# A change to a kernel

A Trainium2 kernel in raw Bass. Each change is traced through the code before it is run; then its result is given, and at the end why.

## The inputs

From the reference program:

~~~python
kernel_name = 'mk_prb_d2_jaxref_r8_7497d0'
~~~

The reference program's inputs, by name, type and shape:

~~~text
L0_attn_x: float32 [1, 2048, 128]
L0_attn_wq: float32 [1024, 128]
L0_attn_w_kv_down: float32 [64, 128]
L0_attn_w_k_up: float32 [1024, 64]
L0_attn_w_v_up: float32 [1024, 64]
L0_attn_wo: float32 [128, 1024]
L0_ffn_weight: float32 [128, 128]
L0_ffn_ln_gamma: float32 [128]
L0_ffn_ln_beta: float32 [128]
L1_attn_q_weight: float32 [128, 16, 8]
L1_attn_v_weight: float32 [128, 16, 8]
L1_attn_out_w: float32 [128, 128]
L1_attn_out_b: float32 [128]
L1_ffn_cn_w1: float32 [128, 128]
L1_ffn_cn_b1: float32 [128]
L1_ffn_cn_w2: float32 [128, 64]
L1_ffn_cn_b2: float32 [64]
L1_ffn_cn_w3: float32 [64, 32]
L1_ffn_cn_b3: float32 [32]
L1_ffn_cn_w4: float32 [32, 1]
L1_ffn_cn_b4: float32 [1]
L1_ffn_gc_w1: float32 [128, 64]
L1_ffn_gc_b1: float32 [64]
L1_ffn_gc_w2: float32 [64, 32]
L1_ffn_gc_b2: float32 [32]
L1_ffn_gc_w3: float32 [32, 1]
L1_ffn_gc_b3: float32 [1]
L1_ffn_adaptive_range: float32 [1]
~~~

## The kernel

This version passes the check below. Parts that the changes do not touch are left out, as marked.

~~~python
from contextlib import ExitStack
import concourse.bass as bass
from concourse import mybir
F32 = mybir.dt.float32
BF16 = mybir.dt.bfloat16
F16 = mybir.dt.float16
I32 = mybir.dt.int32
ALU = mybir.AluOpType
ACT = mybir.ActivationFunctionType
AX = mybir.AxisListType
P = 128
S = 2048
D = 128
H = 16
HD = 64
L = 64
PAIRS = H // 2
CH = 512
NCH = S // CH
NT = S // P
UNITS = sum((4 * c + 4) // 2 for c in range(NCH))
LAG = 3
WORK_BANKS = 3
POOL_UNITS = (26, 28, 32, 34, 36)
HIGH_LAG = 3
WCOLS = (PAIRS + 1) * P
PBUF = 4
RA_BUFS = 4
MSHIFT = 2048.0
SUM_SCALE = 32.0
TWIST_SIGNS = (1.0, -1.0, -1.0, 1.0)
NEG = -1.0e30
LN_EPS, FFN_EPS, EPS, QB = 1e-5, 1e-3, 1e-5, 128.0
CYCLES = 3
UNIT = [(c, k) for c in range(NCH) for k in range(0, 4 * c + 4, 2)]
CHUNK_END = {u: c for u, (c, k) in enumerate(UNIT) if k == 4 * c + 2}
PIECES = [(t, k, min(CH, (t + 1) * P - k)) for t in range(NT) for k in range(0, (t + 1) * P, CH)]
MAXES = len(PIECES)
PER_SLOT = 2
AHEAD = 13
ROPES = 2 * NCH
SUM_LAG, OUT_LAG = 3, 4
SLOTS = 2 * UNITS
START = 5
ROPE_SLOTS = tuple(1 + 5 * k // 2 for k in range(ROPES))
SWAPPED_PER_PAIR = 64 * ROPES // RA_BUFS
ROTATE_LAG = 1
CHUNK_MAXED = {max(p for p, (t, _, _) in enumerate(PIECES) if t // 4 == c): c for c in range(NCH)}
def rope_of_slot(w, lag):
    ahead, at = divmod(w - lag, SLOTS)
    return (ROPE_SLOTS.index(at), ahead + 1) if w >= lag and at in ROPE_SLOTS else None
def works_of_slot(w, more):
    def pieces(w):
        e, p = divmod((w + AHEAD) * PER_SLOT, MAXES)
        return [(e, p + j) for j in range(PER_SLOT)] if e < 2 or more else []
    first, second, last = [], [], []
    for e, p in pieces(w - 1):
        if p in CHUNK_MAXED:
            first.append(("mrow", CHUNK_MAXED[p], e))
    for (e, p), place in zip(pieces(w), (first, second)):
        place.append(("max", p, e))
    if more and rope_of_slot(w, 0):
        k, pairs = rope_of_slot(w, 0)
        second.append(("rope", k, 2 * pairs))
    for lag, kind in ((SUM_LAG, "sum"), (OUT_LAG, "out")):
        e, u = divmod(w - lag, UNITS)
        if e >= 0 and (e < 2 or more) and u in CHUNK_END:
            (last if kind == "sum" else first).append((kind, CHUNK_END[u], e))
    return first, second, last
def plan(slots, first, more):
    n, uses = first, {}
    for w in slots:
        uses[w] = []
        for place in works_of_slot(w, more):
            uses[w].append([(*use, n + j) for j, use in enumerate(place)])
            n += len(place)
    return uses
def in_order(uses):
    return [use for w in uses for place in uses[w] for use in place]
PROLOGUE = [("rope", r) for r in range(2 * ROPES)]
for _p in range(AHEAD * PER_SLOT):
    PROLOGUE += [("max", _p)] + ([("mrow", CHUNK_MAXED[_p])] if _p in CHUNK_MAXED else [])
POOL_LOWS = [{g - UNITS * e for g in POOL_UNITS if g // UNITS == e} for e in range(2)]
def pool_units(g):
    return g // SLOTS * len(POOL_UNITS) + sum(p < g % SLOTS for p in POOL_UNITS)
BODY = plan(range(START, SLOTS + START), 0, True)
LAST = plan(range(START, SLOTS + START), 0, False)
BEFORE = len(PROLOGUE) + len(in_order(plan(range(START), 0, True)))
FIRST = (len(in_order(BODY)) - BEFORE) % WORK_BANKS
PEELED = plan(range(START), FIRST + len(PROLOGUE), True)
FFN_AFTER = (13, 15, 17, 19)
SCORES_AFTER = 21
PIECES_BEFORE = (START + AHEAD) * PER_SLOT
ROWS_BEFORE = sum(kind == "mrow" for kind, *_ in PROLOGUE + in_order(PEELED))
def build(nc, x, wqT, wkT, wv, woT, mats, cols, rows, cosT, sinT, out):
    with ExitStack() as ctx:
        def sb(name, shape, dt=F32):
            return ctx.enter_context(nc.sbuf_tensor(name, shape, dt))
        def ps(name, shape):
            return ctx.enter_context(nc.psum_tensor(name, shape, F32))
        def sem(name):
            return ctx.enter_context(nc.semaphore(name))
        ST = ps("ST", [P, 3, CH])
        WK = ps("WK", [P, WORK_BANKS, CH])
        OU = ps("OU", [P, CH])
        RS = ps("RS", [P, CH])
        X = sb("X", [P, NT, D])
        XN = sb("XN", [P, NT, D])
        ACC = sb("ACC", [P, NT, D])
        XNT = sb("XNT", [P, S])
        XH = sb("XH", [P, S], F16)
        XL = sb("XL", [P, S], F16)
        LT = sb("LT", [P, S], F16)
        LS = sb("LS", [P, NT, 2, L], F16)
        COS = sb("COS", [P, S])
        SIN = sb("SIN", [P, S])
        WQH = sb("WQH", [P, WCOLS], F16)
        WQL = sb("WQL", [P, WCOLS], F16)
        WKH = sb("WKH", [P, WCOLS], F16)
        WKL = sb("WKL", [P, WCOLS], F16)
        GGH = sb("GGH", [P, H * D], F16)
        GGL = sb("GGL", [P, H * D], BF16)
        MA = sb("MA", [P, mats.shape[1]])
        CO = sb("CO", [P, cols.shape[1]])
        RW = sb("RW", [1, rows.shape[1]])
        QS = sb("QS", [P, 2, S], F16)
        QM = sb("QM", [HD + 1, 2, S], F16)
        KK = sb("KK", [P, 2, S], F16)
        KL = sb("KL", [HD + 1, 2, S], F16)
        SG = sb("SG", [P, 4, S], F16)
        PR = sb("PR", [P, PBUF, 2, CH])
        PL = sb("PL", [P, PBUF, 2, CH], F16)
        SUMS = sb("SUMS", [P, 2, 2, CH])
        SUMH = sb("SUMH", [P, 2, 2, CH], F16)
        SUML = sb("SUML", [P, 2, 2, CH], BF16)
        RL = sb("RL", [P, 2, 4])
        MP = sb("MP", [P, NT, 4])
        NM = sb("NM", [P, NT])
        MM = sb("MM", [P, 2, 4], F16)
        MT = sb("MT", [4, 2, P], F16)
        ST6 = sb("ST6", [P, NT, 6])
        MV = sb("MV", [P, NT, 2])
        SD = sb("SD", [P, NT])
        RD = sb("RD", [P, NT])
        RD2 = sb("RD2", [P, NT])
        AM = sb("AM", [P, 6])
        AMG = sb("AMG", [P, 6])
        EX = sb("EX", [P, 6])
        IV = sb("IV", [P, 6])
        SC = sb("SC", [P, 8])
        TC = sb("TC", [P, 16])
        ONE = sb("ONE", [P, 32], BF16)
        IDB = sb("IDB", [P, P], BF16)
        IDH = sb("IDH", [P, P], F16)
        MK = sb("MK", [P, 2, P], BF16)
        SEL = sb("SEL", [P, 1])
        SELB = sb("SELB", [P, 1], BF16)
        EPSC = sb("EPSC", [P, 2])
        WT = sb("WT", [P, 2 * D])
        M1 = sb("M1", [P, 2, D])
        RAW = PR[:, :, :, :].rearrange("p b j n -> p (b j n)")
        WQ = RAW[:, 0:WCOLS]
        WKU = RAW[:, WCOLS:2 * WCOLS]
        WV = SUMS[0:HD, :, :, :].rearrange("p b s n -> p (b s n)").rearrange("p (h a l) -> p h a l", h=H, a=2)
        WO = PL[0:HD, :, :, :].bitcast(F32).rearrange("p b j n -> p (b j n)").rearrange("p (h m) -> p h m", h=H)
        Z = XN
        ZT = XNT
        RA = XN[:, :, :].rearrange("p (b t) d -> p b (t d)", b=RA_BUFS)
        RB = XNT[:, :].rearrange("p (b j n) -> p b j n", b=2, j=2)
        RB0 = ACC[:, :, :].rearrange("p (b j t) d -> p b j (t d)", b=2, j=2)
        RSW = X[:, :, :].rearrange("p (b t) d -> p b (t d)", b=RA_BUFS)
        TW = SG[:, 0:2, :].bitcast(F32).rearrange("p a n -> p (a n)")
        H1 = PR[:, :, 0, :]
        H2 = PR[:, 0:2, 1, :]
        S0 = XN[:, :, :].rearrange("p (c t) d -> p c (t d)", c=NCH)
        H3 = PR[:, 2, 1, :]
        TH = PL[:, :, :, :].bitcast(F32).rearrange("p b j n -> p b (j n)")
        B4 = (ST[:, 0, :], ST[:, 1, :], ST[:, 2, :], WK[:, 2, :])
        LATS_BANKS = (OU, RS)
        GG_BANKS = (ST[:, 0, :], ST[:, 1, :], ST[:, 2, :], OU[:, :])
        ZT_BANKS = (RS[:, :], ST[:, 0, :], ST[:, 1, :], ST[:, 2, :])
        FFN_BANKS = (OU[:, :], RS[:, :], OU[:, :], RS[:, :])
        NB = (WK[:, 0, :], WK[:, 1, :], OU[:, :], RS[:, :])
        PH = PR[:, :, :, :].bitcast(BF16).rearrange("p b j (n two) -> p b j n two", two=2)[:, :, :, :, 1]
        def mat(n, rows_=P, cols_=D):
            return MA[0:rows_, n * D:n * D + cols_]
        (IDENT, WD2, W_FFN, MASK_QK, MASK_KQ, Q1, Q1T, V1, WO1T, BLK,
         CW1, CW2, CW3, CW4, GW1, GW2, GW3) = range(17)
        (C_B1, C_B2, C_B3, C_B4, G_B1, G_B2, G_B3, AR, SIGN, GAMMA, BETA) = range(11)
        x_in, w_in, m_in = sem("x_in"), sem("w_in"), sem("m_in")
        t_in, g_in = sem("t_in"), sem("g_in")
        dve = sem("dve_chain")
        pool = sem("pool_chain")
        var_ready, std_ready = sem("var_ready"), sem("std_ready")
        xn_ready, xnt_ready, xt_copied = sem("xn_ready"), sem("xnt_ready"), sem("xt_copied")
        split_ready, am_ready, amg_ready = sem("split_ready"), sem("am_ready"), sem("amg_ready")
        iv_ready, wd_ready, w0_high, w0_ready = sem("iv_ready"), sem("wd_ready"), sem("w0_high"), sem("w0_ready")
        latt_ready, latt_high, latt_used = sem("latt_ready"), sem("latt_high"), sem("latt_used")
        lats_ready, lats_high, lats_used = sem("lats_ready"), sem("lats_high"), sem("lats_used")
        gg_ready, gg_scale, gg_high, gg_used = sem("gg_ready"), sem("gg_scale"), sem("gg_high"), sem("gg_used")
        w_scaled, w_high, w_low = sem("w_scaled"), sem("w_high"), sem("w_low")
        const_ready, kl_ready = sem("const_ready"), sem("kl_ready")
        rd2_ready, z_scaled = sem("rd2_ready"), sem("z_scaled")
        z_ready, zt_ready, zt_copied = sem("z_ready"), sem("zt_ready"), sem("zt_copied")
        zmax_ready, zmaxg_ready, wf_ready = sem("zmax_ready"), sem("zmaxg_ready"), sem("wf_ready")
        ffn_ready = sem("ffn_ready")
        rope_ready, max_ready, mrow_ready = sem("rope_ready"), sem("max_ready"), sem("mrow_ready")
        sum_ready, out_ready = sem("sum_ready"), sem("out_ready")
        rope_copied, rope_product, rope_summed = sem("rope_copied"), sem("rope_product"), sem("rope_summed")
        halves_swapped = [sem(f"halves_swapped{b}") for b in range(RA_BUFS)]
        high_ready, low_ready = sem("high_ready"), sem("low_ready")
        stacked = [sem("slot0_stacked"), sem("slot1_stacked")]
        stacked_low = [sem("slot0_low_stacked"), sem("slot1_low_stacked")]
        piece_done, mneg_ready, mparts_ready = sem("piece_done"), sem("mneg_ready"), sem("mparts_ready")
        mt_copied, mrow_stacked = sem("mt_copied"), [sem("mrow_stacked0"), sem("mrow_stacked1")]
        scores_ready, probs_ready = sem("scores_ready"), sem("probs_ready")
        low_probs, low_probs_pool = sem("low_probs"), sem("low_probs_pool")
        ou_copied, rs_copied, sums_high, sums_low = sem("ou_copied"), sem("rs_copied"), sem("sums_high"), sem("sums_low")
        unit_summed = sem("unit_summed")
        rl_ready, acc_ready = sem("rl_ready"), sem("acc_ready")
        x1_stats, x1_std, x1n, x1t, x1t_copied = (sem("x1_stats"), sem("x1_std"), sem("x1n"), sem("x1t"),
                                                  sem("x1t_copied"))
        m1_ready, m1_copied = sem("m1_ready"), sem("m1_copied")
        gc_mm, gc_act, gc_done = sem("gc_mm"), sem("gc_act"), sem("gc_done")
        layer1, layer2, layer3, layer4 = sem("layer1"), sem("layer2"), sem("layer3"), sem("layer4")
        h1_ready, h2_ready, h3_ready, th_ready = sem("h1_ready"), sem("h2_ready"), sem("h3_ready"), sem("th_ready")
        s0_ready = sem("s0_ready")
        swapped_in, cn_out = [sem(f"swapped_in{c}") for c in range(NCH)], sem("cn_out")
        y_ready, y_done, stored = sem("y_ready"), sem("y_done"), sem("stored")
        block = ctx.enter_context(nc.Block())
        def first_blocks(w):
            return w[:, :].rearrange("p (b n) -> p b n", n=P)[:, ::PAIRS, :]
        def bank_of(n):
            return n % WORK_BANKS
        def scores_bank(w, j):
            return (2 * (w % SLOTS) + j - 2 * START) % (2 * SLOTS) % 3
        def bank_read(kind, a, e, i, back=0):
            if kind == "rope":
                return rope_copied, i * ROPES + ((e // 2 - 1 - back) * ROPES + a + 1)
            if kind == "max":
                return piece_done, i * (2 * MAXES) + ((e - 2 * back) * MAXES + a + 1)
            chunks = (e - 2 * back) * NCH + a + 1
            if kind == "mrow":
                return mt_copied, i * (2 * NCH) + chunks
            return (rl_ready, i * (2 * NCH) + chunks) if kind == "sum" else (acc_ready, i * (2 * NCH) + (chunks + NCH))
        @block.sync
        def _(sp):
# ... lines 248 to 259 left out
            def stack_q(slot, i, pair_):
                n = pair_ * (2 * NCH)
                q0 = slot * HD
                sp.wait_ge(high_ready, i * (2 * NCH) + (n + NCH))
                sp.wait_ge(low_ready, i * (2 * NCH) + (n + NCH))
                if pair_:
                    sp.wait_ge(scores_ready, 2 * (i * SLOTS + (slot + 1) * UNITS))
                sp.dma_start(QS[0:HD, slot, :], SG[q0:q0 + HD, 0, :]).then_inc(stacked[slot], 16)
                sp.dma_start(QS[HD:P, slot, :], SG[q0:q0 + HD, 1, :]).then_inc(stacked[slot], 16)
            def stack_k(slot, i, pair_):
                n, q0 = pair_ * (2 * NCH), slot * HD
                sp.wait_ge(high_ready, i * (2 * NCH) + (n + 2 * NCH))
                sp.dma_start(KK[0:HD, slot, :], SG[q0:q0 + HD, 2, :]).then_inc(stacked[slot], 16)
                sp.dma_start(KK[HD:P, slot, :], SG[q0:q0 + HD, 2, :]).then_inc(stacked[slot], 16)
                sp.dma_start(QM[0:HD, slot, :], SG[q0:q0 + HD, 0, :]).then_inc(stacked_low[slot], 16)
                sp.wait_ge(low_ready, i * (2 * NCH) + (n + 2 * NCH))
                sp.dma_start(KL[0:HD, slot, :], SG[q0:q0 + HD, 3, :]).then_inc(stacked_low[slot], 16)
            def mrow(i, e, c):
                sp.wait_ge(mt_copied, i * (2 * NCH) + e * NCH + c + 1)
                sp.dma_start(QM[HD:HD + 1, e % 2, c * CH:(c + 1) * CH], MT[:, c % 2, :]).then_inc(mrow_stacked[c % 2], 16)
# ... lines 280 to 284 left out
            mrow(0, 0, 2)
            def swap(i, k, pairs=1):
                sp.wait_ge(rope_copied, i * ROPES + ((pairs - 1) * ROPES + k + 1))
                b = k % RA_BUFS
                for q in range(4):
                    to, of = q * (HD // 2), (q ^ 1) * (HD // 2)
                    sp.dma_start(RSW[to:to + HD // 2, b, :], RA[of:of + HD // 2, b, :]).then_inc(halves_swapped[b], 16)
            def pair(i, more):
                for (e, c), swaps in (((0, 3), (2,)), ((1, 0), (3,)), ((1, 1), (4, 5))):
                    for k in swaps if more else ():
                        swap(i, k)
                    mrow(i, e, c)
                if more:
                    swap(i, 6)
                    swap(i, 7)
                    stack_q(0, i, 1)
                mrow(i, 1, 2)
                if more:
                    stack_k(0, i, 1)
                for e, c in ((1, 3),) + (((2, 0), (2, 1)) if more else ()):
                    mrow(i, e, c)
                if more:
                    stack_q(1, i, 1)
                    stack_k(1, i, 1)
                    mrow(i, 2, 2)
                    swap(i, 0, 2)
                    swap(i, 1, 2)
# ... lines 312 to 333 left out
        def _(pe):
            def tile_T(src_tile, c, copied, n):
                bank = B4[c]
                for t in range(4):
                    mm = pe.transpose(bank[:, t * P:(t + 1) * P], src_tile(4 * c + t), mat(IDENT))
                mm.then_inc(n, 1)
# ... lines 340 to 350 left out
            def latent_by_token():
                pe.wait_ge(m1_copied, 3)
                for g in range(2):
                    for t in range(8):
                        mm = pe.matmul(LATS_BANKS[g][:, t * L:(t + 1) * L],
                                       XNT[:, (8 * g + t) * P:(8 * g + t + 1) * P], WT[:, 0:L],
                                       start=True, stop=True, skip_group_check=True)
                    mm.then_inc(lats_ready, 1)
            def latent_to_model():
                pe.wait_ge(g_in, 48)
                for h in range(H):
                    if h % 4 == 0:
                        pe.wait_ge(zt_copied, min(h // 4 + 2, NCH))
                    mm = pe.matmul(GG_BANKS[h // 4][:, h % 4 * D:(h % 4 + 1) * D],
                                   WV[:, h, :, :].rearrange("d a l -> d (a l)"), WO[:, h, :],
                                   start=True, stop=True, skip_group_check=True)
                    if h % 4 == 3:
                        mm.then_inc(gg_ready, 1)
            def ffn_transposes():
                pe.wait_ge(z_scaled, 1)
                pe.wait_ge(lats_used, 2)
                pe.wait_ge(latt_used, NCH)
                for c in range(NCH):
                    for t in range(4):
                        mm = pe.transpose(ZT_BANKS[c][:, t * P:(t + 1) * P], Z[:, 4 * c + t, :], mat(IDENT))
                    mm.then_inc(zt_ready, 1)
            def ffn(c):
                pe.wait_ge(wf_ready, 1)
                pe.wait_ge(gg_used, 4)
                pe.wait_ge(z_ready, 1)
                if c >= 2:
                    pe.wait_ge(acc_ready, c - 1)
                for t in range(4):
                    mm = pe.matmul(FFN_BANKS[c][:, t * P:(t + 1) * P],
                                   ZT[:, (4 * c + t) * P:(4 * c + t + 1) * P], WT[:, P:2 * P],
                                   start=True, stop=True, skip_group_check=True)
                mm.then_inc(ffn_ready, 1)
# ... lines 388 to 390 left out
                def w(t):
                    return t[:, block_ * P:block_ * P + P] if isinstance(block_, int) else t[:, bass.ds(block_ * P, P)]
# ... lines 393 to 400 left out
            def max_piece(p, n, slot):
                t, k, w = PIECES[p]
                bank = WK[:, bank_of(n), 0:w]
                diagonal = k + w == (t + 1) * P
                mm = pe.matmul(bank, QS[:, slot, t * P:(t + 1) * P], KK[:, slot, k:k + w],
                               start=True, stop=not diagonal)
                if diagonal:
                    mm = pe.matmul(WK[:, bank_of(n), w - P:w], IDB[:, :], MK[:, 0, :], start=False, stop=True)
                mm.then_inc(max_ready, 1)
            def mrow(c, n, chunks):
                pe.wait_ge(mparts_ready, chunks + 1)
                pe.transpose(WK[:, bank_of(n), :].bitcast(F16)[0:4, 0:P], MM[:, c % 2, :], IDH[:, :])\
                    .then_inc(mrow_ready, 1)
# ... lines 414 to 429 left out
            def values(g, chunks):
                c, k0 = UNIT[g % UNITS]
                new = k0 == 0 and g > 0
                if new:
                    pe.wait_ge(ou_copied, chunks)
# ... lines 435 to 444 left out
                for j in range(2):
                    row = 0 if c == 0 else 64 * j
                    for part, src in enumerate((PH, PL)):
                        mm = pe.matmul(RS[row + 32 * part:row + 32 * part + 32, n0[j]:CH], ONE[:, :],
                                       src[:, b, j, n0[j]:CH], start=(k0 == 0 and (j == 0 or c > 0)),
                                       stop=(k0 == 4 * c + 2), skip_group_check=True)
                mm.then_inc(unit_summed, 1)
            def sums(e, c, n):
                rows_ = HD if c == 0 else P
                for t in range(4):
                    for part in (SUMH, SUML):
                        mm = pe.matmul(WK[:, bank_of(n), t:t + 1], part[0:rows_, c % 2, 1, t * P:(t + 1) * P],
                                       SELB[0:rows_, :], start=part is SUMH, stop=part is SUML, skip_group_check=True)
                mm.then_inc(sum_ready, 1)
            def outs(e, c, n, i):
                at = bass.ds(i * (2 * D) + e * D, D) if not isinstance(i, int) else slice((2 * i + e) * D, (2 * i + e + 1) * D)
                for t in range(4):
                    o, ts = WK[:, bank_of(n), t * P:(t + 1) * P], slice(t * P, (t + 1) * P)
                    pe.matmul(o, SUMH[:, c % 2, 0, ts], GGH[:, at], start=True, stop=False, skip_group_check=True)
                    pe.matmul(o, SUMH[:, c % 2, 0, ts], GGL[:, at], start=False, stop=False, skip_group_check=True)
                    mm = pe.matmul(o, SUML[:, c % 2, 0, ts], GGH[:, at], start=False, stop=True, skip_group_check=True)
                mm.then_inc(out_ready, 1)
            def pair(i, slots, more, before=None):
                units = i * SLOTS
                used = list(before or [])
                def work(kind, a, e, n):
                    if len(used) < WORK_BANKS:
                        was = [use for use in in_order(BODY) if bank_of(use[3]) == bank_of(n)][-1]
                        pe.wait_ge(*bank_read(*was[:3], i, back=1))
                        pe.wait_ge(piece_done, i * (2 * MAXES) + PIECES_BEFORE)
                        pe.wait_ge(mt_copied, i * (2 * NCH) + ROWS_BEFORE)
                    else:
                        was, b, f = used[-WORK_BANKS][:3]
                        pe.wait_ge(*((rope_product, b + 1) if f is None else bank_read(was, b, f, i)))
                    used.append((kind, a, e))
                    if kind == "rope":
                        rope(a // NCH, a % NCH, n, i + e // 2)
                    elif kind == "mrow":
                        mrow(a, n, i * (2 * NCH) + e * NCH + a)
                    elif kind == "max":
                        if a == 0:
                            pe.wait_ge(stacked[e % 2], i * 64 + 64 * (e // 2 + 1))
                        max_piece(a, n, e % 2)
                    elif kind == "sum":
                        pe.wait_ge(sums_low, i * (2 * NCH) + e * NCH + a + 1)
                        sums(e, a, n)
                    else:
                        outs(e, a, n, i)
                for w, (first, second, last) in slots.items():
                    g = w + LAG
                    made = g < SLOTS or more
                    for use in first:
                        work(*use)
                    if made:
                        c, k0 = UNIT[g % UNITS]
                        if k0 == 0:
                            if c == 0:
                                pe.wait_ge(stacked_low[g // UNITS % 2], i * 32 + 32 * (g // SLOTS) + 32)
                            pe.wait_ge(mrow_stacked[c % 2], i * 64 + 32 * (g // UNITS) + 16 * (c // 2) + 16)
                        scores(g, 0, units)
                    for use in second:
                        work(*use)
                    if made:
                        scores(g, 1, units)
                    if w < SLOTS or more:
                        (e, u) = divmod(w, UNITS)
                        c, k0 = UNIT[u]
                        if u in POOL_LOWS[e % 2]:
                            pe.wait_ge(low_probs_pool, i * len(POOL_UNITS) + pool_units(w) + 1)
                        else:
                            pe.wait_ge(low_probs, i * (SLOTS - len(POOL_UNITS)) + w - pool_units(w) + 1)
                        values(w, i * (2 * NCH) + e * NCH + c)
                    for use in last:
                        work(*use)
            pe.wait_ge(const_ready, 1)
            for n, (kind, a) in enumerate(PROLOGUE):
# ... lines 521 to 523 left out
                if kind == "rope":
# ... lines 525 to 533 left out
                    if a == 2 * NCH - 1:
                        latent_by_token()
                    if a == 2 * ROPES - 1:
                        ffn_transposes()
                        latent_to_model()
# ... lines 539 to 566 left out
            def layer_1(n):
                cs = slice(n % NCH * CH, (n % NCH + 1) * CH)
                if n < NCH:
                    pe.wait_ge(x1t_copied, n + 1)
                else:
                    pe.wait_ge(cn_out, n - NCH + 1)
                pe.matmul(NB[n % NCH], mat(CW1), (XNT if n < NCH else COS)[:, cs], start=True, stop=True)\
                    .then_inc(layer1, 1)
            def layer_2(cyc, p):
                pe.wait_ge(h1_ready, cyc * NCH + 2 * p + 2)
                for j in range(2):
                    mm = pe.matmul(NB[2 * p][64 * j:64 * j + 64, :], mat(CW2, P, 64), H1[:, 2 * p + j, :],
                                   start=True, stop=True, skip_group_check=True)
                mm.then_inc(layer2, 1)
            def layer_3(cyc):
                pe.wait_ge(h2_ready, 2 * cyc + 2)
                for c in range(NCH):
                    rows_ = slice(64 * (c % 2), 64 * (c % 2) + 64)
                    mm = pe.matmul(NB[1][32 * c:32 * c + 32, :], MA[rows_, CW3 * D:CW3 * D + 32], H2[rows_, c // 2, :],
                                   start=True, stop=True, skip_group_check=True)
                mm.then_inc(layer3, 1)
            def layer_4(cyc, c):
                pe.wait_ge(h3_ready, cyc + 1)
                rows_ = slice(32 * c, 32 * c + 32)
                pe.matmul(NB[c], MA[rows_, CW4 * D:(CW4 + 1) * D], H3[rows_, :], start=True, stop=True)\
                    .then_inc(layer4, 1)
            def attention(c):
                for t in range(4):
                    o = B4[c][:, t * P:(t + 1) * P]
                    pe.matmul(o, XNT[:, (4 * c + t) * P:(4 * c + t + 1) * P], M1[:, 0, :], start=t == 0, stop=False,
                              skip_group_check=True)
                    pe.matmul(o, RW[:, D:2 * D], RW[:, 0:D], start=False, stop=False, skip_group_check=True)
            def plus(part, c, ready):
                pe.wait_ge(ready, (CYCLES - 1) * NCH + c + 1)
                for t in range(4):
                    mm = pe.matmul(B4[c][:, t * P:(t + 1) * P], part[:, c, t * P:(t + 1) * P], mat(IDENT),
                                   start=False, stop=part is TH, skip_group_check=True)
                return mm
            def transposed(c):
                pe.wait_ge(x1n, 4 * c + 4)
                tile_T(lambda t: XN[:, t, :], c, None, x1t)
# ... lines 608 to 651 left out
        def _(v):
            chain = [0]
            def link(ins):
                chain[0] += 1
                ins.then_inc(dve, 1)
                v.wait_ge(dve, chain[0])
# ... lines 658 to 690 left out
            def powers_of_two(a, b):
                link(v.tensor_scalar(AMG[:, a:b], AMG[:, a:b], 1e-30, None, ALU.max))
                link(v.tensor_scalar(EX[:, a:b].bitcast(I32), AMG[:, a:b].bitcast(I32), 0x7F800000, None,
                                     ALU.bitwise_and))
                return v.reciprocal(IV[:, a:b], EX[:, a:b])
# ... lines 696 to 717 left out
            def z_part_1():
                v.wait_ge(zt_copied, NCH)
                v.tensor_reduce(AM[:, 0:1], ZT[:, :], AX.X, ALU.max, apply_absolute_value=True)\
                    .then_inc(zmax_ready, 1)
            def z_part_2():
                v.wait_ge(zmaxg_ready, 1)
                link(v.reciprocal(SC[:, 2:3], AMG[:, 0:1]))
                link(v.tensor_scalar(SC[:, 2:3], SC[:, 2:3], QB, None, ALU.mult))
                link(v.tensor_scalar(ZT[:, :], ZT[:, :], SC[:, 2:3], QB - EPS, ALU.mult, ALU.min))
                v.tensor_scalar(ZT[:, :], ZT[:, :], EPS - QB, None, ALU.max).then_inc(z_ready, 1)
            def other_weights():
                v.wait_ge(g_in, 48)
                v.tensor_reduce(AM[0:HD, 3:4], WV[:, :, 0, :], AX.XY, ALU.max, apply_absolute_value=True)
                v.tensor_reduce(AM[0:HD, 4:5], WO[:, :, :], AX.XY, ALU.max, apply_absolute_value=True)
                v.tensor_reduce(AM[:, 5:6], mat(W_FFN), AX.X, ALU.add, apply_absolute_value=True).then_inc(am_ready, 1)
# ... lines 733 to 746 left out
            def gg_lows():
                for q in range(4):
                    at = slice(q * CH, (q + 1) * CH)
                    v.wait_ge(gg_high, q + 1)
                    v.scalar_tensor_tensor(out=GGL[:, at], in0=GG_BANKS[q], scalar=SC[:, 6:7], in1=GGH[:, at],
                                           op0=ALU.mult, op1=ALU.subtract).then_inc(gg_used, 1)
            def add_ffn(c):
                if c == 0:
                    v.wait_ge(low_ready, 2 * NCH)
                v.wait_ge(ffn_ready, c + 1)
                v.scalar_tensor_tensor(out=ACC[:, 4 * c:4 * c + 4, :].rearrange("p t d -> p (t d)"),
                                       in0=FFN_BANKS[c], scalar=SC[:, 5:6],
                                       in1=X[:, 4 * c:4 * c + 4, :].rearrange("p t d -> p (t d)"),
                                       op0=ALU.mult, op1=ALU.add).then_inc(acc_ready, 1)
            v.wait_ge(t_in, 32)
            between = {2: z_part_2, 5: scales, 9: gg_lows}
            def max_of(p, n, h):
                t, k, w = PIECES[p]
                v.wait_ge(max_ready, h * MAXES + p + 1)
                v.tensor_reduce(MP[:, t, k // CH:k // CH + 1], WK[:, bank_of(n), 0:w], AX.X, ALU.max)\
                    .then_inc(piece_done, 1)
            def mneg(c, i, e):
                chunks = i * (2 * NCH) + e * NCH + c
                v.wait_ge(piece_done, (i * (2 * MAXES) + e * MAXES) + max(p for p, d in CHUNK_MAXED.items() if d == c) + 1)
                best = MP[:, 4 * c:4 * c + 4, 0]
                if c:
                    v.tensor_reduce(NM[:, 4 * c:4 * c + 4], MP[:, 4 * c:4 * c + 4, 0:c + 1], AX.X, ALU.max)\
                        .then_inc(mneg_ready, 1)
                    best = NM[:, 4 * c:4 * c + 4]
                    v.wait_ge(mneg_ready, i * (2 * NCH - 2) + e * (NCH - 1) + c)
                if not (isinstance(i, int) and i == 0 and e == 0 and c < 2):
                    v.wait_ge(mrow_ready, chunks - 1)
                v.tensor_scalar(MM[:, c % 2, :], best, -1.0 / MSHIFT, None, ALU.mult).then_inc(mparts_ready, 1)
            def mrow_copy(c, n, chunks):
                v.wait_ge(mrow_ready, chunks + 1)
                v.tensor_copy(MT[:, c % 2, :], WK[:, bank_of(n), :].bitcast(F16)[0:4, 0:P]).then_inc(mt_copied, 1)
            def low_of(g, units):
                c, k0 = UNIT[g % UNITS]
                b = g % PBUF
                v.wait_ge(probs_ready, 2 * (units + g + 1))
                if k0 < 4 * c:
                    last = v.tensor_tensor(PL[:, b, :, :], PR[:, b, :, :], PH[:, b, :, :], ALU.subtract)
                else:
                    for j in range(2):
                        n0 = (k0 + j - 4 * c) * P
                        last = v.tensor_tensor(PL[:, b, j, n0:CH], PR[:, b, j, n0:CH], PH[:, b, j, n0:CH],
                                               ALU.subtract)
                last.then_inc(low_probs, 1)
            def recip(c, n, chunks):
                v.wait_ge(sum_ready, chunks + 1)
                v.reciprocal(RL[:, c % 2, :], WK[:, bank_of(n), 0:4]).then_inc(rl_ready, 1)
            def add_out(c, n, chunks):
                v.wait_ge(out_ready, chunks + 1)
                v.wait_ge(rl_ready, chunks + 1)
                v.wait_ge(acc_ready, chunks + NCH)
                for t in range(4):
                    a = ACC[:, 4 * c + t, :]
                    last = v.scalar_tensor_tensor(out=a, in0=WK[:, bank_of(n), t * P:(t + 1) * P],
                                                  scalar=RL[:, c % 2, t:t + 1], in1=a,
                                                  op0=ALU.mult, op1=ALU.add)
                last.then_inc(acc_ready, 1)
            def works(uses, i):
                for kind, a, e, n in uses:
                    h = i * 2 + e
                    chunks = i * (2 * NCH) + e * NCH + a
                    if kind == "max":
                        t, k, _ = PIECES[a]
                        if k == 0 and t % 4 == 0:
                            v.wait_ge(mparts_ready, i * (2 * NCH) + e * NCH + t // 4)
                        max_of(a, n, h)
# ... lines 817 to 825 left out
            def stats(c):
                v.wait_ge(acc_ready, (H - 1) * NCH + c + 1 + NCH)
                for t in range(4 * c, 4 * c + 4):
                    last = v.bn_stats(ST6[:, t, :], ACC[:, t, :])
                link(last)
                for t in range(4 * c, 4 * c + 4):
                    last = v.bn_aggr(MV[:, t, :], ST6[:, t, :])
                last.then_inc(x1_stats, 1)
            def pair(i, slots, more):
                for w, (first, second, last) in slots.items():
                    works(first, i)
                    works(second, i)
                    if (w + 1 < SLOTS or more) and (w + 1) % SLOTS not in POOL_UNITS:
                        low_of(w + 1, i * SLOTS)
                    works(last, i)
                    for kind, c, e, _ in first:
                        if kind == "out" and e == 1 and not more and c < NCH - 1:
                            stats(c)
            for n, (kind, a) in enumerate(PROLOGUE, FIRST):
                if kind == "rope":
                    k, c, swapped = a // 2, a // 2 % NCH, a % 2
                    v.wait_ge(rope_ready, a + 1)
                    if k >= 2 and swapped == 0:
                        v.wait_ge(low_ready, k - 1)
                    v.tensor_tensor(RB0[:, k % 2, swapped, :], WK[:, bank_of(n), :],
# ... lines 851 to 856 left out
                    if a == NCH + 1:
                        v.wait_ge(m1_ready, 3)
                        v.tensor_copy(M1[:, 0, :], RS[:, 0:D]).then_inc(m1_copied, 1)
                    if a == 2 * ROPES - 1:
                        other_weights()
                        z_part_1()
# ... lines 863 to 912 left out
                        .then_inc(s0_ready, 1)
                    last = v.tensor_scalar(TW[:, cs], TW[:, cs], TC[:, 1:2], None, ALU.mult)
                link(last)
                for c in range(NCH):
                    cs = slice(c * CH, (c + 1) * CH)
                    v.wait_ge(th_ready, cyc * NCH + c + 1)
                    prod = v.tensor_tensor(TH[:, c, :], TH[:, c, :], TW[:, cs], ALU.mult)
                    if cyc < CYCLES - 1:
                        link(prod)
                        v.tensor_tensor(COS[:, cs], S0[:, c, :], TH[:, c, :], ALU.add).then_inc(cn_out, 1)
                    else:
                        prod.then_inc(cn_out, 1)
            for c in range(NCH):
                v.wait_ge(y_ready, c + 1)
                v.tensor_tensor(X[:, 4 * c:4 * c + 4, :].rearrange("p t d -> p (t d)"),
                                ACC[:, 4 * c:4 * c + 4, :].rearrange("p t d -> p (t d)"),
                                B4[c], ALU.add).then_inc(y_done, 1)
        @block.scalar
        def _(act):
            act.wait_ge(var_ready, 1)
            act.activation(SD[:, :], MV[:, :, 1], ACT.Sqrt, bias=EPSC[:, 0:1]).then_inc(std_ready, 1)
            act.wait_ge(var_ready, 2)
            act.activation(SD[:, :], RD2[:, :], ACT.Sqrt, bias=EPSC[:, 1:2]).then_inc(std_ready, 1)
            for c in range(NCH):
                act.wait_ge(xnt_ready, c + 1)
                act.activation(XNT[:, c * CH:(c + 1) * CH], B4[c], ACT.Copy)
                act.activation(XH[:, c * CH:(c + 1) * CH], B4[c], ACT.Copy).then_inc(xt_copied, 1)
            act.wait_ge(iv_ready, 1)
            for k, (raw, hi) in enumerate(((WQ, WQH), (WKU, WKH))):
                act.activation(first_blocks(hi), first_blocks(raw), ACT.Copy, scale=IV[:, 2 * k:2 * k + 1])\
                    .then_inc(w0_high, 1)
            for c in range(NCH):
                act.wait_ge(latt_ready, c + 1)
                act.activation(LT[:, c * CH:(c + 1) * CH], B4[c], ACT.Copy).then_inc(latt_high, 1)
            def high(k, n, rb=RB):
                kind, c = divmod(k, NCH)
                act.wait_ge(rope_summed, n + 1)
                act.activation(SG[:, 2 * kind, c * CH:(c + 1) * CH], rb[:, k % 2, 0, :], ACT.Copy).then_inc(high_ready, 1)
            def probs(g, units):
                c, k0 = UNIT[g % UNITS]
                act.wait_ge(unit_summed, units + g + 1)
                for j in range(2):
                    n0 = max(0, k0 + j - 4 * c) * P
                    act.wait_ge(scores_ready, 2 * (units + g) + j + 1)
                    act.activation(PR[:, g % PBUF, j, n0:CH], ST[:, scores_bank(g - LAG, j), n0:CH], ACT.Exp,
                                   scale=SC[:, 0:1]).then_inc(probs_ready, 1)
            def copy_chunk(e, c, w, i):
                act.wait_ge(unit_summed, i * SLOTS + PBUF + w + 1)
                if not isinstance(i, int) or i > 0 or c >= 2:
                    act.wait_ge(acc_ready, i * (2 * NCH) + e * NCH + c - 1 + NCH)
                n = i * (2 * NCH) + e * NCH + c + 1
                act.activation(SUMS[:, c % 2, 0, :], OU[:, :], ACT.Copy, scale=1.0 / SUM_SCALE).then_inc(ou_copied, 1)
                act.activation(SUMS[:, c % 2, 1, :], RS[:, :], ACT.Copy).then_inc(rs_copied, 1)
                act.wait_ge(ou_copied, n)
                act.wait_ge(rs_copied, n)
                act.activation(SUMH[:, c % 2, :, :], SUMS[:, c % 2, :, :], ACT.Copy).then_inc(sums_high, 1)
            def rope_copy(k, e, n, i):
                m = (e // 2 - 1) * ROPES + k
                act.wait_ge(rope_ready, i * ROPES + (2 * ROPES + m + 1))
                act.wait_ge(rope_product, i * (2 * ROPES) + (2 * ROPES + 2 * (m - RA_BUFS) + 2))
                act.activation(RA[:, k % RA_BUFS, :], WK[:, bank_of(n), :], ACT.Copy).then_inc(rope_copied, 1)
            def pair(i, slots, more):
                for w, (first, second, last) in slots.items():
                    if more and rope_of_slot(w, HIGH_LAG):
                        k, pairs = rope_of_slot(w, HIGH_LAG)
                        if k == 0:
                            for slot in range(2):
                                act.wait_ge(stacked[slot], i * 64 + 64 * pairs)
                                act.wait_ge(stacked_low[slot], i * 32 + 32 * pairs)
                        high(k, i * ROPES + (pairs * ROPES + k))
                    for kind, a, e, n in second:
                        if kind == "rope":
                            rope_copy(a, e, n, i)
                    if w + LAG < SLOTS or more:
                        probs(w + LAG, i * SLOTS)
                    e, u = divmod(w, UNITS)
                    if u in CHUNK_END and (w < SLOTS or more):
                        copy_chunk(e, CHUNK_END[u], w, i)
            for k in range(2 * NCH):
                high(k, k, RB0)
                if k == NCH:
                    for g in range(2):
                        act.wait_ge(lats_ready, g + 1)
                        act.activation(LS[:, 8 * g:8 * g + 8, 0, :],
                                       LATS_BANKS[g][:, :].rearrange("p (t l) -> p t l", l=L), ACT.Copy)\
                            .then_inc(lats_high, 1)
            act.wait_ge(split_ready, NCH)
            for c in range(NCH):
                act.wait_ge(zt_ready, c + 1)
                act.activation(ZT[:, c * CH:(c + 1) * CH], ZT_BANKS[c], ACT.Identity, bias=CO[:, BETA:BETA + 1],
                               scale=CO[:, GAMMA:GAMMA + 1]).then_inc(zt_copied, 1)
            for k, (raw, hi) in enumerate(((WQ, WQH), (WKU, WKH))):
                act.wait_ge(w_scaled, k + 1)
                act.activation(hi[:, P:H * HD], raw[:, P:H * HD], ACT.Copy).then_inc(w_high, 1)
            act.wait_ge(gg_scale, 1)
            for q in range(4):
                act.wait_ge(gg_ready, q + 1)
                act.activation(GGH[:, q * CH:(q + 1) * CH], GG_BANKS[q], ACT.Copy, scale=SC[:, 6:7]).then_inc(gg_high, 1)
            act.wait_ge(w_low, 2)
            for g in range(LAG):
                probs(g, 0)
            pair(0, PEELED, True)
            with act.Fori(0, PAIRS - 1) as i:
                pair(i, BODY, True)
            pair(PAIRS - 1, LAST, False)
            act.wait_ge(x1_stats, NCH)
            act.activation(SD[:, :], MV[:, :, 1], ACT.Sqrt, bias=EPSC[:, 0:1]).then_inc(x1_std, 1)
            act.activation(TC[:, 15:16], EPSC[:, 0:1], ACT.Gelu)
            for c in range(NCH):
                act.wait_ge(x1t, c + 1)
                act.activation(XNT[:, c * CH:(c + 1) * CH], B4[c], ACT.Copy)\
                    .then_inc(x1t_copied, 1)
            def gelu(dst, bank, bias, ready):
                act.activation(dst, bank, ACT.Gelu, bias=CO[:, bias:bias + 1]).then_inc(ready, 1)
            for cyc in range(CYCLES):
                for c in range(NCH):
                    act.wait_ge(layer1, cyc * NCH + c + 1)
                    gelu(H1[:, c, :], NB[c], C_B1, h1_ready)
                for p in range(2):
                    act.wait_ge(layer2, 2 * cyc + p + 1)
                    gelu(H2[:, p, :], NB[2 * p], C_B2, h2_ready)
                    if cyc == 0 and p == 0:
                        act.wait_ge(gc_mm, 1)
                        act.activation(TC[0:64, 5:6], B4[0][0:64, 0:1], ACT.Gelu, bias=CO[0:64, G_B1:G_B1 + 1])\
                            .then_inc(gc_act, 1)
                if cyc == 0:
                    act.wait_ge(gc_mm, 2)
                    act.activation(TC[0:32, 6:7], B4[0][0:32, 0:1], ACT.Gelu, bias=CO[0:32, G_B2:G_B2 + 1])\
                        .then_inc(gc_act, 1)
                act.wait_ge(layer3, cyc + 1)
                gelu(H3, NB[1], C_B3, h3_ready)
                if cyc == 0:
                    act.wait_ge(gc_mm, 3)
                    act.activation(TC[:, 7:8], B4[0][:, 0:1], ACT.Tanh, bias=TC[:, 11:12], scale=0.5)\
                        .then_inc(gc_act, 1)
                for c in range(NCH):
                    act.wait_ge(layer4, cyc * NCH + c + 1)
                    if cyc:
                        act.wait_ge(cn_out, (cyc - 1) * NCH + c + 1)
                    act.activation(TH[:, c, :], NB[c], ACT.Tanh, bias=TC[:, 10:11], scale=0.5).then_inc(th_ready, 1)
        @block.gpsimd
        def _(pool):
            pool.memset(KL[HD:HD + 1, :, :], MSHIFT).then_inc(kl_ready, 1)
            pool.wait_ge(kl_ready, 1)
            pool.wait_ge(am_ready, 1)
            pool.partition_all_reduce(AMG[:, 0:3], AM[:, 0:3], P, bass.bass_isa.ReduceOp.max).then_inc(amg_ready, 1)
            pool.wait_ge(amg_ready, 1)
            pool.wait_ge(rd2_ready, 1)
            pool.wait_ge(xnt_ready, NCH)
            for t in range(NT):
                last = pool.tensor_scalar(Z[:, t, :], XN[:, t, :], RD2[:, t:t + 1], None, ALU.mult)
            last.then_inc(z_scaled, 1)
            def rotated(k):
                kind, c = divmod(k, NCH)
                return 2 * kind, slice(c * CH, (c + 1) * CH)
            def add(k, n):
                pool.wait_ge(rope_product, n * 2 + 2)
                pool.tensor_tensor(RB[:, k % 2, 0, :], RB[:, k % 2, 0, :], RB[:, k % 2, 1, :], ALU.add).then_inc(rope_summed, 1)
            def low(k, n, rb=RB):
                part, cs = rotated(k)
                pool.wait_ge(high_ready, n + 1)
                pool.tensor_tensor(SG[:, part + 1, cs], rb[:, k % 2, 0, :], SG[:, part, cs], ALU.subtract)\
                    .then_inc(low_ready, 1)
            for k in range(2 * NCH):
                low(k, k, RB0)
            def scale_weights(k):
                raw = (WQ, WKU)[k]
                pool.tensor_scalar(raw[:, P:H * HD], raw[:, P:H * HD], IV[:, 2 * k:2 * k + 1], None, ALU.mult)\
                    .then_inc(w_scaled, 1)
            pool.wait_ge(low_ready, 2 * NCH)
            pool.wait_ge(am_ready, 2)
            pool.partition_all_reduce(AMG[:, 3:5], AM[:, 3:5], P, bass.bass_isa.ReduceOp.max).then_inc(amg_ready, 1)
            pool.partition_all_reduce(AMG[:, 5:6], AM[:, 5:6], P, bass.bass_isa.ReduceOp.add).then_inc(amg_ready, 1)
            pool.wait_ge(amg_ready, 3)
            scale_weights(0)
            pool.wait_ge(w_scaled, 1)
            pool.wait_ge(zmax_ready, 1)
            pool.partition_all_reduce(AMG[:, 0:1], AM[:, 0:1], P, bass.bass_isa.ReduceOp.max)\
                .then_inc(zmaxg_ready, 1)
            pool.wait_ge(zmaxg_ready, 1)
            scale_weights(1)
            for k, (raw, hi, lo) in enumerate(((WQ, WQH, WQL), (WKU, WKH, WKL))):
                pool.wait_ge(w_high, k + 1)
                pool.tensor_tensor(lo[:, P:H * HD], raw[:, P:H * HD], hi[:, P:H * HD], ALU.subtract).then_inc(w_low, 1)
            def low_of(g, units):
                c, k0 = UNIT[g % UNITS]
                assert k0 < 4 * c
                pool.wait_ge(probs_ready, 2 * (units + g + 1))
                pool.tensor_tensor(PL[:, g % PBUF, :, :], PR[:, g % PBUF, :, :], PH[:, g % PBUF, :, :], ALU.subtract)\
                    .then_inc(low_probs_pool, 1)
            def pair(i, slots, more):
                for w, (first, second, last) in slots.items():
                    if (w + 2 < SLOTS or more) and (w + 2) % SLOTS in POOL_UNITS:
                        low_of(w + 2, i * SLOTS)
                    e, u = divmod(w - 1, UNITS)
                    if u in CHUNK_END and w > 0 and (w - 1 < SLOTS or more):
                        c = CHUNK_END[u]
                        pool.wait_ge(sums_high, i * (2 * NCH) + e * NCH + c + 1)
                        pool.tensor_tensor(SUML[:, c % 2, :, :], SUMS[:, c % 2, :, :], SUMH[:, c % 2, :, :],
                                           ALU.subtract).then_inc(sums_low, 1)
                    if more and rope_of_slot(w, HIGH_LAG + 1) and rope_of_slot(w, HIGH_LAG + 1)[0] == ROPES - 1:
                        low(ROPES - 1, i * ROPES + 2 * ROPES - 1)
                    if more and rope_of_slot(w, ROTATE_LAG):
                        k, pairs = rope_of_slot(w, ROTATE_LAG)
                        m = i * ROPES + (pairs * ROPES + k)
                        part, cs = rotated(k)
                        b = k % RA_BUFS
                        pool.wait_ge(low_ready, m - 1)
                        pool.wait_ge(rope_copied, i * ROPES + ((pairs - 1) * ROPES + k + 1))
                        pool.tensor_tensor(RB[:, k % 2, 0, :], RA[:, b, :], COS[:, cs], ALU.mult).then_inc(rope_product, 1)
                        pool.wait_ge(halves_swapped[b], i * SWAPPED_PER_PAIR + ((pairs - 1) * SWAPPED_PER_PAIR + 64 * (k // RA_BUFS) + 64))
                        pool.tensor_tensor(RB[:, k % 2, 1, :], RSW[:, b, :], SIN[:, cs], ALU.mult)\
                            .then_inc(rope_product, 1)
                        add(k, m)
                        if k:
                            low(k - 1, m - 1)
            pair(0, PEELED, True)
            with pool.Fori(0, PAIRS - 1) as i:
                pair(i, BODY, True)
            pair(PAIRS - 1, LAST, False)
def causal(transposed):
    import numpy as np
    m = np.triu(np.full((P, P), NEG, np.float32), 1)
    return m.T if transposed else m
def rotary():
    import numpy as np
    inv = (1.0 / np.float32(10000.0) ** (np.arange(0, HD, 2, dtype=np.float32) / np.float32(HD))).astype(np.float32)
    ang = (np.arange(S, dtype=np.float32)[None, :] * inv[:, None]).astype(np.float64)
    cos, sin = np.cos(ang).astype(np.float32), np.sin(ang).astype(np.float32)
    return np.concatenate([cos] * 4), np.concatenate([-sin, sin] * 2)
def kernel(**inputs):
    import numpy as np
    import concourse.bacc as bacc
    from concourse import mybir as mb
    from concourse.bass_utils import run_bass_kernel_spmd as run
    g = {k: np.asarray(v) for k, v in inputs.items()}
    def with_swapped(w):
        swapped = w[:P].reshape(2, 2, HD // 2, -1)[:, ::-1].reshape(P, -1)
        return np.concatenate([w, swapped]).T
    def wide(a):
        a = a if a.ndim == 2 else a[None, :]
        full = np.zeros((P, D), np.float32)
        full[:a.shape[0], :a.shape[1]] = a
        return full
    q1, v1 = (g[f"L1_attn_{n}_weight"].reshape(D, D) for n in "qv")
    wd = g["L0_attn_w_kv_down"].T
    blocks = np.kron(np.eye(H, dtype=np.float32), np.full((D // H, D // H), (D // H) ** -0.5, np.float32))
    c, z = "L1_ffn_cn_", "L1_ffn_gc_"
    mats = [np.eye(P, dtype=np.float32), np.concatenate([wd, wd], 1), g["L0_ffn_weight"],
            causal(False), causal(True),
            q1, q1.T, v1, g["L1_attn_out_w"].T, blocks,
            g[c + "w1"], g[c + "w2"], np.concatenate([g[c + "w3"]] * 2), np.broadcast_to(np.concatenate([g[c + "w4"]] * 4), (P, P)),
            g[z + "w1"], g[z + "w2"], np.broadcast_to(g[z + "w3"], (32, P))]
    vecs = [g[c + "b1"], np.tile(g[c + "b2"], 2), np.tile(g[c + "b3"], 4), np.broadcast_to(g[c + "b4"], (P,)),
            g[z + "b1"], g[z + "b2"], np.broadcast_to(g[z + "b3"], (P,)),
            np.broadcast_to(g["L1_ffn_adaptive_range"], (P,)), np.repeat(TWIST_SIGNS, P // 4),
            g["L0_ffn_ln_gamma"], g["L0_ffn_ln_beta"]]
    cols = np.zeros((P, len(vecs)), np.float32)
    for n, vec in enumerate(vecs):
        cols[:vec.size, n] = vec
    cos, sin = rotary()
    wq, wk = g["L0_attn_wq"], g["L0_attn_w_k_up"]
    arrays = dict(
        x=g["L0_attn_x"][0], wqT=with_swapped(wq), wkT=with_swapped(wk),
        wv=g["L0_attn_w_v_up"], woT=g["L0_attn_wo"].T, mats=np.concatenate([wide(m) for m in mats], 1),
        cols=cols, rows=np.concatenate([g["L1_attn_out_b"], np.ones(P, np.float32)])[None, :],
        cosT=cos, sinT=sin)
    nc = bacc.Bacc("TRN2", target_bir_lowering=False, num_devices=1)
    arrays = {k: np.ascontiguousarray(a) for k, a in arrays.items()}
    args = {k: nc.dram_tensor(k, a.shape, mb.dt.from_np(a.dtype), kind="ExternalInput").ap()
            for k, a in arrays.items()}
    args["out"] = nc.dram_tensor("out", (S, D), F32, kind="ExternalOutput").ap()
    build(nc, **args)
    r = run(nc, [arrays], core_ids=[0])
    return np.asarray(r.results[0]["out"]).reshape(1, S, D)
~~~

## The check

Each version is built for the chip and then run in the instruction-level simulator with its race detector on. The run must end, and the outputs must be finite and agree with the reference within bounds. A version can fail by a data race, a semaphore race, a deadlock, NaN or inf, wrong values, a read of memory that it has not written, or a refusal by the build. The simulator fills memory that was never written with NaN and refuses most reads of bytes that still belong to an earlier tile.

## Change 1, to the kernel above

~~~diff
--- before.py
+++ after.py
@@ -22,7 +22,7 @@
 LAG = 3
 WORK_BANKS = 3
 POOL_UNITS = (26, 28, 32, 34, 36)
-HIGH_LAG = 3
+HIGH_LAG = 5
 WCOLS = (PAIRS + 1) * P
 PBUF = 4
 RA_BUFS = 4
@@ -42,9 +42,9 @@
 SUM_LAG, OUT_LAG = 3, 4
 SLOTS = 2 * UNITS
 START = 5
-ROPE_SLOTS = tuple(1 + 5 * k // 2 for k in range(ROPES))
+ROPE_SLOTS = tuple(5 * k // 2 for k in range(ROPES))
 SWAPPED_PER_PAIR = 64 * ROPES // RA_BUFS
-ROTATE_LAG = 1
+ROTATE_LAG = 2
 CHUNK_MAXED = {max(p for p, (t, _, _) in enumerate(PIECES) if t // 4 == c): c for c in range(NCH)}
 def rope_of_slot(w, lag):
     ahead, at = divmod(w - lag, SLOTS)
~~~

### Trace

1. Hunks, in order.
   - `HIGH_LAG` 3 → 5: moves ACT's `high` (reads RB, writes SG, increments `high_ready`). Through `HIGH_LAG + 1` it also moves Pool's `low(ROPES - 1, ...)`.
   - `ROPE_SLOTS`: drops the leading `1 +`. Moves PE's `rope` into WK and ACT's `rope_copy` into RA.
   - `ROTATE_LAG` 1 → 2: touches Pool's rotation (RA, RSW → RB, `rope_product`, `rope_summed`, `low`).

2. Slot numbers. UNITS = 2+4+6+8 = 20, SLOTS = 40, ROPES = 8, START = 5. `5 * k // 2` gives 0, 2, 5, 7, 10, 12, 15, 17; before it was 1, 3, 6, 8, 11, 13, 16, 18.
   - Rotations: 2, 4, 7, 9, 12, 14, 17, 19, the same slots as before.
   - Highs: 5, 7, 10, 12, 15, 17, 20, 22; before 4, 6, 9, 11, 14, 16, 19, 21.
   - Last low: slot 23 instead of 22.

3. Do the WK bank counts survive? PEELED covers w = 0..4 and holds ropes at 0 and 2 (two before, at 1 and 3). BODY covers 5..44 and holds ropes at 5, 7, 10, 12, 15, 17 and, for pairs = 2, at 40 and 42: eight, as before. LAST has `more` False and no rope. BEFORE, FIRST and the length of BODY are therefore unchanged, and PE's `work` takes its waits from the same `used` list that yields the banks. The body of `rope` is left out, so its internal waits are not judged.

4. Is RA reused safely by the earlier copy? `rope_copy` waits `rope_product` for the second product of rope m-4, which covers both Pool products of that rope. With m = 0 the value is 16 - 8 + 2 = 10, below what the prologue provides by its 16. That wait does not depend on the slot, so it still closes the reuse.

5. Is RB overwritten while a later `high` still reads it? The rotation of rope m waits `low_ready, m - 1`, so lows 0..m-2 are complete, and low m-2 waited `high_ready, m - 1`. RB alternates by `k % 2`, so its last users are finished. Closed.

6. Where does the first `high` of a pair now fall? Before, slot 4 was in PEELED (pairs 1), and slot 44 in BODY matched with pairs 2. With lag 5 the matching slots are 5 and 45. Slot 5 is in BODY with pairs = 1; 45 is outside `range(START, SLOTS + START)`. PEELED now issues no `high`; each BODY trip issues k = 0..7 of pair i+1. Its `stacked` wait, i*64 + 64, is the value the old slot 44 asked for in the preceding trip.

7. Who waits on that `high`? Pool, in the rotation: `if k: low(k - 1, m - 1)`, and `low` waits `high_ready, n + 1`. In PEELED w = 4: k = 1, pairs 1, m = 9, so `low(0, 8)` waits `high_ready` 9. ACT supplies the 9th at BODY i = 0, w = 5, after `rope_summed` 9, which Pool made at w = 2. Pool pauses, but ACT's route through PEELED does not need Pool past w = 4. No cycle there.

8. Middle trip, i = 3, w = 44: m = 24 + 16 + 1 = 41, `low(0, 40)` waits `high_ready` 41. Highs by the end of trip 3: 8 + 4*8 = 40. The 41st comes in trip 4 at w = 5, and Pool has already added rope 40 at w = 42. Again only a delay.

9. Last trip, `Fori(0, PAIRS - 1)` ends with i = 6. Pool at w = 44: `rope_of_slot(44, 2)` is divmod(42, 40) = (1, 2), giving k = 1, pairs 2. m = 48 + 16 + 1 = 65, so `low(0, 64)` waits `high_ready` 65. ACT's total: 8 in the prologue (`for k in range(2 * NCH): high(k, k, RB0)`), 0 in PEELED, 7*8 = 56 in BODY: 64. LAST calls `pair(PAIRS - 1, LAST, False)`, and `if more and rope_of_slot(w, HIGH_LAG)` bars any more. Before, PEELED gave one and the total was 8 + 1 + 56 = 65, exactly the value needed. After the change the 65th increment does not exist.

10. Does the stall reach other engines? Pool never enters LAST, so `low_of` for POOL_UNITS and the later SUML splits do not run. PE in LAST waits `low_probs_pool` and `sums_low` beyond what exists. ACT and VectorE then wait for PE. The left-out body of `values` cannot add a `high_ready` increment, since `high` is a printed ACT function with all its calls printed.

11. Ranking: the waits for RA, RB and SG reuse hold, so no race was found ahead of the stall. The missing 65th `high_ready` is certain on every schedule. The forecast is a hang: Pool stops at slot 44 of the last loop trip, and the kernel cannot end.

Verdict before the run: it deadlocks (chance of passing: 3 in 100).

### Result

The version deadlocked.

~~~text
DeadlockException: Deadlock detected!
simulate(): machine quiescent with 25 timeline(s) still parked — deadlock:
  core 0 I-222: parked on SemWait { wait: SyncWait { sync_type: semaphore, id: 164, ant_name: Some("mt_copied"), wait_mode: sem_ge_imm, wait_value: Some(61), wait_reg: None }, receive_overhead_ns: 0 }
  core 0 I-2561: parked on SemWait { wait: SyncWait { sync_type: semaphore, id: 174, ant_name: Some("sums_low"), wait_mode: sem_ge_imm, wait_value: Some(58), wait_reg: None }, receive_overhead_ns: 29 }
  core 0 I-4643: parked on SemWait { wait: SyncWait { sync_type: semaphore, id: 146, ant_name: Some("sum_ready"), wait_mode: sem_ge_imm, wait_value: Some(58), wait_reg: None }, receive_overhead_ns: 7 }
[cut]
~~~

## Trying a fix

Step 9 found this: Pool lacks `high_ready` 65. Hence no `sums_low` 58 (7*8+0+1+1, chunk 1 in LAST); `sum_ready` 58 and `mt_copied` 61 (chunk 0, head 1) follow. The message is cut. The first high must land inside PEELED, at slot 4: `HIGH_LAG` is at fault.

~~~diff
--- before.py
+++ after.py
@@ -23,5 +23,5 @@
 WORK_BANKS = 3
 POOL_UNITS = (26, 28, 32, 34, 36)
-HIGH_LAG = 5
+HIGH_LAG = 4
 WCOLS = (PAIRS + 1) * P
 PBUF = 4
~~~

With lag 4 the highs fall in slots 4, 6, 9, 11, 14, 16, 19 and 21, and the last low in slot 22. PEELED supplies one high, so the total is 8 + 1 + 56 = 65, which Pool needs at slot 44. The ropes stay one slot earlier and rotation keeps lag 2. The remaining risk is the left-out body of `rope` and a race hidden in the last pair, but the reuse waits do not depend on slots. Chance of passing: 93 in 100.

The patched version passed the check.

The run confirms that one `high` in PEELED removes the deadlock; the patched version was not run on a chip. The patch cures the fault by supplying the increment. The cause's "must land inside PEELED" is too strong: the wait behind `low(k - 1, m - 1)` in Pool's rotation is another place to mend. Given up is the later `high`: highs and last low return to their old slots, while the ropes stay one slot earlier.

## Why change 1 failed

The rule comes from the code: a wait must not exceed the increments that exist. Before the change, PEELED's one `high` kept ACT one ahead of the loop trips, which is what Pool's `low(k - 1, m - 1)` needs at the end of the last trip, since LAST has `more` False. A chip would hang too (not run); the Trainium skill's page on debugging hangs lists unsatisfiable semaphore waits as a cause.

The trace in hindsight. Step 9 decided it. Pool's own wait for `high_ready` 65 is not among the printed message lines; it follows from the count, and the printed `sums_low` 58 fits it. Step 10's "PE in LAST waits `low_probs_pool` and `sums_low`" is false as to `low_probs_pool` and true as to `sums_low`. PE reaches `sums` for chunk 1 at w = 8 and parks there. The first `low_probs_pool` wait of LAST is at w = 26 and is never reached. The slot lists of step 2, the eight BODY ropes of step 3 and the delays of steps 7 and 8 recount correctly. Step 4's "by its 16" rests on prologue lines left out. Step 3's clause that `used` yields the banks is false: the banks come from the `n` that `plan` assigns, and a use made while `used` holds fewer than `WORK_BANKS` entries takes its waits from `in_order(BODY)`; the unchanged counts stand. The failing run does not test PE's WK bank waits past w = 8 of LAST. The patched version ran to the end with the ropes in their new slots, which supports steps 3 to 5 in the simulator, though its highs fall one slot earlier than in the failing version.

To carry over. When a lag in a peeled and looped pipeline changes, total each semaphore's increments over prologue, peeled slots, all trips and the tail, and compare with the largest wait anywhere, in the final trip and in the tail. A producer may slide past the loop's end while its consumer, tied to another lag, stays inside.
